# A change to a kernel

A Trainium2 kernel in raw Bass. Each change is traced through the code before it is run; then its result is given, and at the end why.

## The inputs

The reference program's inputs, by name, type and shape:

~~~text
x: float32 [32, 56, 128]
ctx_1024: float32 [32, 1500, 128]
L0_attn_Wq: float32 [128, 128]
L0_attn_Wk: float32 [128, 128]
L0_attn_Wv: float32 [128, 128]
L0_attn_Wa: float32 [128, 16]
L0_attn_Wg: float32 [128, 128]
L0_attn_Wo: float32 [128, 128]
L0_attn_A_log: float32 [16]
L0_attn_dt_bias: float32 [16]
L0_attn_rms_w: float32 [8]
L0_xattn_Wq: float32 [128, 128]
L0_xattn_bq: float32 [128]
L0_xattn_Wk: float32 [128, 128]
L0_xattn_bk: float32 [128]
L0_xattn_Wv: float32 [128, 128]
L0_xattn_bv: float32 [128]
L0_ffn_Wr: float32 [8, 128]
L0_ffn_Wg: float32 [8, 512, 128]
L0_ffn_Wu: float32 [8, 512, 128]
L0_ffn_Wd: float32 [8, 128, 512]
L1_attn_wq: float32 [128, 128]
L1_attn_wk: float32 [128, 128]
L1_attn_wv: float32 [128, 128]
L1_attn_wo: float32 [128, 128]
L1_xattn_Wq: float32 [128, 128]
L1_xattn_bq: float32 [128]
L1_xattn_Wk: float32 [128, 128]
L1_xattn_bk: float32 [128]
L1_xattn_Wv: float32 [128, 128]
L1_xattn_bv: float32 [128]
L1_xattn_Wo: float32 [128, 128]
L1_xattn_bo: float32 [128]
L1_ffn_router_w: float32 [128, 8]
L1_ffn_w1: float32 [8, 128, 512]
L1_ffn_b1: float32 [8, 512]
L1_ffn_w2: float32 [8, 512, 128]
L1_ffn_b2: float32 [8, 128]
L1_ffn_sw1: float32 [128, 512]
L1_ffn_sb1: float32 [512]
L1_ffn_sw2: float32 [512, 128]
L1_ffn_sb2: float32 [128]
~~~

## The kernel

This version passes the check below. Parts that the changes do not touch are left out, as marked.

~~~python
from contextlib import ExitStack
import numpy as np
import concourse.bass as bass
from concourse import mybir
F32 = mybir.dt.float32
F32R = mybir.dt.float32r
ALU = mybir.AluOpType
ACT = mybir.ActivationFunctionType
AX_X = mybir.AxisListType.X
B, L, D = 32, 56, 128
NT = B * L
S = 1500
H, DH = 16, 8
G, HG = 4, 4
# ... lines 15 to 17 left out
ST, SW = 12, S // 12
SB = 500
# ... lines 20 to 64 left out
def spread(ap, axis, n):
    ap = ap.unsqueeze(axis)
    shape = list(ap.shape)
    shape[axis] = n
    return ap.broadcast_to(shape)
# ... lines 70 to 75 left out
    def inc(self, instruction):
        instruction.then_inc(self.sem, 1)
    def wait(self, engine, slot, k=None):
        k = self.per if k is None else k
        engine.wait_ge(self.sem, slot * self.per + (self.CREDIT * self.per + k))
def give(engine, *flows):
    for f in flows:
        engine.sem_inc(f.sem, f.CREDIT * f.per)
# ... lines 84 to 106 left out
def normalize(g, tag):
    nc = g.nc
    with ExitStack() as ctx:
        sem = lambda n: g.semaphore(f"{tag}_{n}")
        sq = ctx.enter_context(nc.sbuf_tensor(f"{tag}_sq", [128, NT], F32))
        sd = ctx.enter_context(nc.sbuf_tensor(f"{tag}_sd", [128, NT], F32))
        mean_done, centred, squared, var_done, logged, rooted, normed = (
            sem(n) for n in ("mean", "centred", "squared", "var", "logged", "rooted", "normed"))
# ... lines 115 to 123 left out
        def _(act):
            for c in range(CH):
                act.wait_ge(centred, c + 1)
                nc.scalar.activation(chunk(sq, c), chunk(g.xn, c), ACT.Square).then_inc(squared, 1)
            for c in range(CH):
                act.wait_ge(var_done, c + 1)
                nc.scalar.activation(chunk(sd, c), g.bank(4 + c)[:, 0:CW], ACT.Ln, bias=g.eps_ln[:, 0:1]).then_inc(logged, 1)
# ... lines 131 to 133 left out
        def _(dve):
            for c in range(CH):
                dve.wait_ge(mean_done, c + 1)
                nc.vector.tensor_tensor(chunk(g.xn, c), chunk(g.xt, c), g.bank(c)[:, 0:CW], ALU.subtract).then_inc(centred, 1)
            for c in range(CH):
                dve.wait_ge(rooted, c + 1)
                nc.vector.tensor_tensor(chunk(g.xn, c), chunk(g.xn, c), chunk(sd, c), ALU.mult).then_inc(normed, 1)
            dve.wait_ge(normed, CH)
def setup(g):
    nc = g.nc
    with ExitStack() as ctx:
# ... lines 145 to 154 left out
        def _(dve):
            dve.wait_ge(loaded, 16 * (2 + len(g.small)))
            for name in ("q", "k"):
                plain, turned = (g.w[f"Rw{name}{t}"][:].rearrange("p (a two) -> p a two", two=2) for t in "TS")
                nc.vector.tensor_scalar(turned[:, :, 0], plain[:, :, 1], -1.0, None, ALU.mult).then_inc(filled, 1)
# ... lines 160 to 165 left out
def retention(g):
    nc, c_ = g.nc, g.c
    with ExitStack() as ctx:
        sem = lambda n: g.semaphore(f"ret_{n}")
        sb = lambda n, s, t=F32: ctx.enter_context(nc.sbuf_tensor(f"ret_{n}", s, t))
# ... lines 171 to 177 left out
        projected, squared, summed, rooted, scaled, copied = (
            sem(n) for n in ("projected", "squared", "summed", "rooted", "scaled", "copied"))
        a_done, v_step, s_step, sums_begun = sem("a_done"), sem("v_step"), sem("s_step"), sem("sums_begun")
        with nc.Block() as block:
            @block.tensor
            def _(pe):
# ... lines 184 to 187 left out
                for c in range(CH):
# ... lines 189 to 191 left out
                    nc.tensor.matmul(g.bank(1)[:, 0:CW], g.w["Wk"][:], chunk(g.xn, c), start=True, stop=True).then_inc(projected, 1)
# ... lines 193 to 195 left out
                    mm.then_inc(summed, 1)
            @block.scalar
            def _(act):
# ... lines 199 to 203 left out
                nc.scalar.activation(t1[:], t1[:], ACT.Ln, bias=1.0).then_inc(s_step, 1)
# ... lines 205 to 208 left out
                nc.scalar.activation(decay[:], t1[:], ACT.Ln, bias=g.eps_alpha[:, 0:1]).then_inc(s_step, 1)
                for c in range(CH):
                    act.wait_ge(projected, c + 1)
                    nc.scalar.activation(sq[:, :, c * CW:(c + 1) * CW], g.ps[:, 0:2, 0:CW], ACT.Square).then_inc(squared, 1)
                    act.wait_ge(summed, c + 1)
                    nc.scalar.activation(sq[:, :, c * CW:(c + 1) * CW], g.ps[:, 2:4, 0:CW], ACT.Sqrt).then_inc(rooted, 1)
                    nc.scalar.copy(chunk(xk[:, 0, :], c), chunk(g.xn, c)).then_inc(copied, 1)
# ... lines 216 to 218 left out
            def _(dve):
                dve.wait_ge(a_done, 1)
                z_in = g.bank(7)[:, 0:PAIRS * H].rearrange("p (a h) -> p a h", h=H)
                nc.vector.tensor_tensor(t0[:], z_in, spread(g.w["dt_bias"][:], 1, PAIRS), ALU.add).then_inc(v_step, 1)
                dve.wait_ge(s_step, 4)
                nc.vector.scalar_tensor_tensor(out=t0[:], in0=t0[:], scalar=0.0, in1=t1[:], op0=ALU.max, op1=ALU.add).then_inc(v_step, 1)
                dve.wait_ge(v_step, 2)
                nc.vector.tensor_tensor(t0[:], t0[:], spread(g.w["A_log"][:], 1, PAIRS), ALU.mult).then_inc(v_step, 1)
                inv, limited = sem("inv"), sem("limited")
                for c in range(CH):
# ... lines 229 to 232 left out
                    nc.vector.reciprocal(r, r).then_inc(inv, 1)
                    dve.wait_ge(inv, c + 1)
                    nc.vector.tensor_tensor(chunk(qt, c), g.bank(0)[:, 0:CW], chunk(sq[:, 0, :], c), ALU.mult)
                    nc.vector.tensor_tensor(chunk(kt, c), g.bank(1)[:, 0:CW], chunk(sq[:, 1, :], c), ALU.mult).then_inc(scaled, 1)
                dve.wait_ge(scaled, CH)
        part = [sb(f"part{u}", [128, 2, 2 * L]) for u in range(2)]
# ... lines 239 to 245 left out
        parted, spreadq, dmade, v_out, v_copied, d_out, exped, masked, scored, weighed, pved, own, reduced = (
            flow(n) for n in ("parted", "spreadq", "dmade", "v_out", "v_copied", "d_out", "exped", "masked", "scored",
                              "weighed", "pved", "own", "reduced"))
        with nc.Block() as block:
            @block.gpsimd
            def _(pool):
                give(pool, spreadq)
                def slot(p, u, h):
                    scored.wait(pool, p - 2)
# ... lines 255 to 260 left out
            def _(pe):
                give(pe, v_out, d_out, scored, pved)
                def slot(p, u, h):
                    parted.wait(pe, p)
                    v_copied.wait(pe, p - 1)
# ... lines 266 to 269 left out
                    exped.wait(pe, p - 1)
                    for k in range(2):
                        mm = nc.tensor.matmul(g.ps[:, 2 + k, 0:CW], c_["after"], dm[u][:, 8 * k:8 * k + 8, :], start=True, stop=True)
# ... lines 273 to 280 left out
                def lag(p, u, h):
                    weighed.wait(pe, p)
                    v_copied.wait(pe, p)
                    own.wait(pe, p - 1)
# ... lines 285 to 293 left out
            def _(act):
                give(act, v_copied, exped)
                def slot(p, u, h):
                    v_out.wait(act, p)
# ... lines 298 to 304 left out
            def _(dve):
                give(dve, parted, dmade, masked, weighed, own, reduced)
                def slot(p, u, h):
                    scored.wait(dve, p - 2)
# ... lines 309 to 312 left out
                def slot2(p, u, h):
                    exped.wait(dve, p)
                    masked.inc(nc.vector.tensor_tensor(ee[u][:], ee[u][:], spread(c_["upto"], 1, H), ALU.mult))
                    masked.wait(dve, p)
                    scored.wait(dve, p)
# ... lines 318 to 320 left out
                def lag(p, u, h):
# ... lines 322 to 325 left out
                    own.wait(dve, p)
# ... lines 327 to 333 left out
        with nc.Block() as block:
            @block.tensor
            def _(pe):
                for c in range(CH):
                    nc.tensor.matmul(g.bank(c)[:, 0:CW], g.w["Wg"][:], chunk(g.xn, c), start=True, stop=True).then_inc(gate_out, 1)
                for c in range(CH):
                    pe.wait_ge(squared2, c + 1)
                    nc.tensor.matmul(g.bank(4 + c)[:, 0:CW], c_["head_mean"], chunk(sq1, c), start=True, stop=True).then_inc(meaned, 1)
# ... lines 342 to 345 left out
            def _(act):
# ... lines 347 to 351 left out
                for c in range(CH):
                    act.wait_ge(meaned, c + 1)
                    nc.scalar.activation(chunk(sq2, c), g.bank(4 + c)[:, 0:CW], ACT.Ln, bias=g.eps_rms[:, 0:1]).then_inc(logged2, 1)
# ... lines 355 to 357 left out
            def _(dve):
                for c in range(CH):
                    dve.wait_ge(rooted2, c + 1)
                    nc.vector.tensor_tensor(chunk(ot, c), chunk(ot, c), chunk(sq2, c), ALU.mult).then_inc(normed2, 1)
                    dve.wait_ge(normed2, c + 1)
                    dve.wait_ge(gated, c + 1)
                    nc.vector.scalar_tensor_tensor(out=chunk(ot, c), in0=chunk(ot, c), scalar=g.w["rms_w"][:, 0:1], in1=chunk(gt, c),
                                                   op0=ALU.mult, op1=ALU.mult).then_inc(gmul, 1)
                for c in range(CH):
                    dve.wait_ge(projected2, c + 1)
                    nc.vector.tensor_tensor(chunk(g.xt, c), chunk(g.xt, c), g.bank(c)[:, 0:CW], ALU.add).then_inc(added, 1)
                dve.wait_ge(added, CH)
def project_back(g, tag, weight, source, bias=None):
    nc = g.nc
    with ExitStack() as ctx:
        projected, added = (g.semaphore(f"{tag}_{n}") for n in ("projected", "added"))
# ... lines 374 to 389 left out
def context_attention(g):
    nc, c_ = g.nc, g.c
    scale = 1.0 / float(np.float32(D) ** 0.5)
    with ExitStack() as ctx:
        sem = lambda n: g.semaphore(f"ctx_{n}")
        flow = lambda n, per=1: Flow(sem(n), per)
        sb = lambda n, s, t=F32: ctx.enter_context(nc.sbuf_tensor(f"ctx_{n}", s, t))
        qq = sb("qq", [128, 2, NT])
        zt = sb("zt", [128, NT])
        q_out, q_done, k_out, k_done = sem("q_out"), sem("q_done"), sem("k_out"), sem("k_done")
        with nc.Block() as block:
            @block.tensor
            def _(pe):
                for c in range(CH):
                    nc.tensor.matmul(g.bank(c)[:, 0:CW], g.w["XWq"][:], chunk(g.xn, c), start=True, stop=True).then_inc(q_out, 1)
                for c in range(CH):
                    pe.wait_ge(q_done, c + 1)
                    nc.tensor.matmul(g.bank(4 + c)[:, 0:CW], g.w["XWkT"][:], chunk(qq[:, 0, :], c), start=True, stop=True).then_inc(k_out, 1)
            @block.vector
            def _(dve):
                for c in range(CH):
                    dve.wait_ge(q_out, c + 1)
                    nc.vector.tensor_scalar(chunk(qq[:, 0, :], c), g.bank(c)[:, 0:CW], g.w["Xbq"][:, 0:1], None, ALU.add).then_inc(q_done, 1)
                dve.wait_ge(q_done, CH)
            @block.scalar
            def _(act):
                for c in range(CH):
                    act.wait_ge(k_out, c + 1)
# ... lines 418 to 420 left out
        ct = [sb(f"ct{k}", [128, 3, SB]) for k in range(2)]
        part = [sb(f"part{u}", [128, 2, 2 * L]) for u in range(2)]
# ... lines 423 to 426 left out
        parted, turned, c_copied, scored, peaked, exped, divided, p_turned, p_copied, pved, z_copied = (
            flow(n, k) for n, k in (("parted", 1), ("turned", 6), ("c_copied", 6), ("scored", 1), ("peaked", 3), ("exped", 1),
                                    ("divided", 2), ("p_turned", 3), ("p_copied", 3), ("pved", 1), ("z_copied", 1)))
        with nc.Block() as block:
# ... lines 431 to 440 left out
            def _(pe):
# ... lines 442 to 467 left out
                def slot2(p, u, h):
                    parted.wait(pe, p)
                    c_copied.wait(pe, p)
                    exped.wait(pe, p - 1)
# ... lines 472 to 480 left out
            def _(act):
                give(act, c_copied, exped)
                def slot(p, u, h):
                    scored.wait(act, p - 1)
# ... lines 485 to 487 left out
                def slot2(p, u, h):
                    peaked.wait(act, p)
                    p_turned.wait(act, p - 2)
                    exped.inc(nc.scalar.activation(pr[u][:].rearrange("p (n s) -> p n s", n=3), g.ps[:, 4:7, 0:SB], ACT.Exp,
                                                   bias=small[:, u, 2:3], scale=scale, accum_out=small[:, u, 3:4]))
                rolled(act, PAIRS, slot, None, slot2)
            @block.vector
            def _(dve):
                give(dve, parted, peaked, divided, p_copied, z_copied)
                def slot(p, u, h):
                    scored.wait(dve, p - 2)
                    parted.inc(nc.vector.tensor_copy(part[u][:], qq[:, :, bass.ds(p * (2 * L), 2 * L)]))
                def lag(p, u, h):
                    exped.wait(dve, p)
# ... lines 502 to 512 left out
                def slot2(p, u, h):
                    scored.wait(dve, p)
                    exped.wait(dve, p - 2)
                    c = g.bank(6)[:, SB + 4:SB + 5]
                    peaked.inc(nc.vector.tensor_reduce(small[:, u, 0:1], g.ps[:, 4:7, 0:SB], mybir.AxisListType.XY, ALU.max))
                    peaked.wait(dve, p, 1)
                    peaked.inc(nc.vector.tensor_tensor(small[:, u, 1:2], small[:, u, 0:1], c, ALU.add))
                    peaked.wait(dve, p, 2)
# ... lines 521 to 524 left out
def choose(g, tag, router, capacity=None):
    nc, c_ = g.nc, g.c
    with ExitStack() as ctx:
        sem = lambda n: g.semaphore(f"{tag}_{n}")
        sb = lambda n: ctx.enter_context(nc.sbuf_tensor(f"{tag}_{n}", [128, TT, E], F32))
        sc, hot1, hot2, rest, tmp, w1, w2, pos1, pos2, scan = (sb(n) for n in ("sc", "hot1", "hot2", "rest", "tmp", "w1", "w2", "pos1", "pos2", "scan"))
        row = ctx.enter_context(nc.sbuf_tensor(f"{tag}_row", [128, 8, TT], F32))
        logits_out, centred, exped, stepped, counted, ready, weights_out, copied, kept = (
            sem(n) for n in ("logits_out", "centred", "exped", "stepped", "counted", "ready", "weights_out", "copied", "kept"))
# ... lines 534 to 536 left out
        with nc.Block() as block:
# ... lines 538 to 553 left out
            def _(act):
                act.wait_ge(centred, 1)
                nc.scalar.activation(sc[:], tmp[:], ACT.Exp).then_inc(exped, 1)
                act.wait_ge(weights_out, 1)
                for k in range(4):
                    n = min(4, TT - 4 * k) * 128
                    nc.scalar.copy(g.ct[:, k * 512:k * 512 + n], g.bank(5 + k if k < 3 else 0)[0:E, 0:n]).then_inc(copied, 1)
                act.wait_ge(copied, 4)
            @block.sync
            def _(sp):
                sp.wait_ge(copied, 4)
                sp.dma_start(g.ct_dram, g.ct[:]).then_inc(kept, 16)
                sp.wait_ge(kept, 16)
            @block.vector
            def _(dve):
# ... lines 569 to 576 left out
                v.tensor_tensor(tmp[:], tiles(0), wide(0), ALU.subtract).then_inc(centred, 1)
                dve.wait_ge(exped, 1)
# ... lines 579 to 619 left out
                v.tensor_tensor(w1[:], w1[:], wide(5), ALU.mult).then_inc(ready, 1)
def experts_relu(g):
    nc, c_ = g.nc, g.c
    UN = CH * FT
    with ExitStack() as ctx:
        sem = lambda n: g.semaphore(f"ffn_{n}")
        flow = lambda n, per=1: Flow(sem(n), per)
        sb = lambda n, s, t=F32: ctx.enter_context(nc.sbuf_tensor(f"ffn_{n}", s, t))
# ... lines 628 to 636 left out
        with nc.Block() as block:
            @block.sync
            def _(sp):
                def slot(e, u, h):
# ... lines 641 to 643 left out
                    sp.dma_start(wd[u][:].rearrange("p (f d) -> p f d", d=D), g.d["FWdT"][e].rearrange("(f p) d -> p f d", p=128)).then_inc(loaded[u], 16)
                    sp.dma_start(cb[u][:], spread(g.ct_dram[e], 0, 128)).then_inc(loaded[u], 16)
# ... lines 646 to 684 left out
            def _(dve):
# ... lines 686 to 698 left out
                for c in range(CH):
                    nc.vector.tensor_tensor(chunk(g.xt, c), chunk(g.xt, c), g.bank(c)[:, 0:CW], ALU.add).then_inc(added, 1)
# ... lines 701 to 704 left out
def causal_attention(g):
    nc, c_ = g.nc, g.c
    scale = DH ** -0.5
    with ExitStack() as ctx:
        sem = lambda n: g.semaphore(f"rot_{n}")
        flow = lambda n, per=1: Flow(sem(n), per)
        sb = lambda n, s, t=F32: ctx.enter_context(nc.sbuf_tensor(f"rot_{n}", s, t))
# ... lines 712 to 715 left out
        q_out, q_read, half, whole, copied = sem("q_out"), sem("q_read"), sem("half"), sem("whole"), sem("copied")
        sums_begun = sem("sums_begun")
        with nc.Block() as block:
            @block.tensor
            def _(pe):
                n = 0
                for c in range(CH):
                    for plain, swapped in (("RwqT", "RwqS"), ("RwkT", "RwkS")):
# ... lines 724 to 726 left out
                        nc.tensor.matmul(g.bank(2 * (n % 2) + 1)[:, 0:CW], g.w[swapped][:], chunk(g.xn, c), start=True, stop=True).then_inc(q_out, 1)
                        n += 1
            @block.scalar
            def _(act):
                nc.scalar.copy(xq[:, 0, :], g.xn[:]).then_inc(copied, 1)
                act.wait_ge(copied, 1)
            @block.vector
            def _(dve):
                n = 0
                for c in range(CH):
                    for to in (qt, kt[:]):
                        dve.wait_ge(q_out, n + 1)
# ... lines 739 to 741 left out
                        nc.vector.tensor_tensor(wide(turned[:, 1, :]), wide(g.bank(2 * (n % 2) + 1)[:, 0:CW]), by("sin"), ALU.mult).then_inc(half, 1)
                        dve.wait_ge(half, n + 1)
                        nc.vector.tensor_tensor(chunk(to, c), turned[:, 0, :], turned[:, 1, :], ALU.add).then_inc(whole, 1)
                        dve.wait_ge(whole, n + 1)
                        n += 1
        part = [sb(f"part{u}", [128, 2, 2 * L]) for u in range(2)]
# ... lines 748 to 754 left out
        parted, spreadk, v_out, v_copied, scored, hidden, peaked, centred, exped, summed, divided, p_turned, p_copied, pved, own, reduced = (
# ... lines 756 to 759 left out
        with nc.Block() as block:
            @block.gpsimd
            def _(pool):
                give(pool, spreadk)
                def slot(p, u, h):
                    scored.wait(pool, p - 2)
# ... lines 766 to 771 left out
            def _(pe):
                give(pe, v_out, scored, p_turned, pved)
                def slot(p, u, h):
                    parted.wait(pe, p)
                    v_copied.wait(pe, p - 1)
# ... lines 777 to 788 left out
                def lag(p, u, h):
# ... lines 790 to 796 left out
                    v_copied.wait(pe, p)
                    own.wait(pe, p - 1)
# ... lines 799 to 809 left out
            def _(act):
                give(act, v_copied, exped, p_copied)
                def slot(p, u, h):
                    v_out.wait(act, p)
# ... lines 814 to 824 left out
            def _(dve):
# ... lines 826 to 829 left out
                def slot(p, u, h):
                    scored.wait(dve, p - 2)
                    parted.inc(nc.vector.tensor_copy(part[u][:], xq[:, :, bass.ds(p * (2 * L), 2 * L)]))
                def slot2(p, u, h):
                    scored.wait(dve, p)
# ... lines 835 to 839 left out
                    peaked.inc(nc.vector.tensor_reduce(st[:, u, 0, :], ss[u][:], AX_X, ALU.max))
                    peaked.wait(dve, p)
                    centred.inc(nc.vector.tensor_tensor(ss[u][:], ss[u][:], spread(st[:, u, 0, :], 2, L), ALU.subtract))
                def lag(p, u, h):
                    exped.wait(dve, p)
                    summed.inc(nc.vector.tensor_reduce(st[:, u, 1, :], ss[u][:], AX_X, ALU.add))
                    summed.wait(dve, p, 1)
                    summed.inc(nc.vector.reciprocal(st[:, u, 2, :], st[:, u, 1, :]))
                    summed.wait(dve, p, 2)
                    p_turned.wait(dve, p - 2)
                    divided.inc(nc.vector.tensor_tensor(pp[u][:, :, 0:L], ss[u][:], spread(st[:, u, 2, :], 2, L), ALU.mult))
                    pved.wait(dve, p)
                    reduced.wait(dve, p - 1)
                    mask = c_["head_in_group"].rearrange("p (n v) -> p v n", v=2)
                    for k in range(2):
                        t = nc.vector.tensor_tensor(om[:, k], g.ps[:, 6:8, k * 2 * L:(k + 1) * 2 * L].rearrange("p v (n i) -> p v n i", i=L),
                                                    spread(mask, 3, L), ALU.mult)
                    own.inc(t)
                    own.wait(dve, p)
                    reduced.inc(nc.vector.tensor_reduce(ot[:, bass.ds(p * (2 * L), 2 * L)].rearrange("p (k i) -> p k i", k=2),
                                                        om[:].rearrange("p k v n i -> p k i (v n)"), AX_X, ALU.add))
                rolled(dve, PAIRS, slot, lag, slot2)
                reduced.wait(dve, PAIRS - 1)
        project_back(g, "roto", g.w["RwoT"][:], ot[:])
def head_attention(g):
    nc, c_ = g.nc, g.c
    scale = DH ** -0.5
    QW = HG * L
    V9 = DH + 1
    PEAKS = 2 * G * 3
    with ExitStack() as ctx:
        sem = lambda n: g.semaphore(f"hat_{n}")
# ... lines 872 to 878 stand in the diff
        vs = [sb(f"vs{u}", [SW, ST, H, V9]) for u in range(2)]
        pb = [sb(f"pb{k}", [SW, H * L]) for k in range(3)]
        tops, top = sb("tops", [128, 2 * G, 3]), sb("top", [128, 2 * G])
# ... lines 882 to 894 stand in the diff
                def slot(p, u, h, keys, maxima, sums):
                    if keys:
                        v_out.wait(sp, p - 2)
                        k_out.wait(sp, p - 2)
                        sp.dma_start(ct[u][:], g.d["ctxT"][p]).then_inc(loaded[u], 16)
                    if maxima:
                        q = p - 1
# ... lines 902 to 915 stand in the diff
                    if t == 0:
                        picked.wait(pe, q - 1)
                        v_copied.wait(pe, q)
                    for n, w in ((0, 3), (3, 1)):
                        for j in range(G):
                            mm = nc.tensor.matmul(g.bank(PV)[32 * j:32 * j + V9 * w, n * L:(n + w) * L],
                                                  vs[u][:, t, HG * j + n:HG * j + n + w, :].rearrange("p h e -> p (h e)"),
                                                  pb[t % 3][:, (HG * j + n) * L:(HG * j + n + w) * L],
                                                  start=(t == 0 and n == 0), stop=(t == ST - 1), skip_group_check=True)
# ... lines 925 to 976 stand in the diff
                        weigh(p - 2, u, ST - 1)
# ... lines 978 to 993 stand in the diff
                    for n in range(2):
                        mm = nc.tensor.matmul(g.bank(c)[:, 0:CW], g.w[f"HWo{n}"][:], chunk(ot[:, n, :], c), start=(n == 0), stop=(n == 1))
# ... lines 996 to 1002 stand in the diff
                            q = p - 2
                            scored.wait(act, q, t + 1)
                            summed.wait(act, *((q, t - 2) if t >= 3 else (q - 1, ST - 2 + t)))
                            exped.inc(nc.scalar.activation(pb[t % 3][:].rearrange("p (n i) -> p n i", n=2), g.ps[0:SW, 2 * (t % 2):2 * (t % 2) + 2, 0:2 * QW],
                                                           ACT.Exp, scale=scale))
                        if maxima and t < 3:
                            v_out.wait(act, p - 1, t + 1)
                            if t == 0:
# ... lines 1011 to 1037 stand in the diff
                v = nc.vector
                v.memset(g.bank(PV), 0.0).then_inc(filled, 1)
                for u in range(2):
                    v.memset(k3[u][96:128].bitcast(F32), 1.0).then_inc(filled, 1)
# ... lines 1042 to 1072 stand in the diff
                        top_out.wait(dve, q - 1)
                        topped.inc(v.tensor_reduce(top[0:2 * L, :], tops[0:2 * L], AX_X, ALU.max))
                    if sums:
                        q = p - 2
                        summed.wait(dve, q)
                        picked.wait(dve, q - 1)
                        own.inc(v.tensor_tensor(om[:], g.bank(PV)[:, 0:3 * L].rearrange("p (h i) -> p h i", h=3),
                                                spread(c_["head_of_three"], 2, L), ALU.mult))
                        own.wait(dve, q)
                        normed.wait(dve, q - 1)
                        picked.inc(v.tensor_reduce(on[:, 0, :], om[:].rearrange("p h i -> p i h"), AX_X, ALU.add))
                        picked.inc(v.tensor_copy(on[:, 1, :], g.bank(PV)[:, 3 * L:4 * L]))
                    if maxima:
                        q = p - 1
# ... lines 1087 to 1098 stand in the diff
                normed.wait(dve, B - 1)
                for c in range(CH):
                    for n in range(2):
                        t = v.tensor_scalar(chunk(ot[:, n, :], c), chunk(ot[:, n, :], c), g.w["Hbv2"][:, n:n + 1], None, ALU.add)
                    t.then_inc(biased, 1)
                for c in range(CH):
                    dve.wait_ge(projected, c + 1)
                    x = chunk(g.xt, c)
                    v.scalar_tensor_tensor(out=x, in0=g.bank(c)[:, 0:CW], scalar=g.w["Hbo"][:, 0:1], in1=x, op0=ALU.add, op1=ALU.add).then_inc(added, 1)
                dve.wait_ge(added, CH)
def staged(engine, n, slot):
    slot(0, 0, 0, True, False, False)
    slot(1, 1, 0, True, True, False)
    with engine.Fori(0, (n - 2) // 2) as turn:
# ... lines 1113 to 1116 left out
def experts_silu(g):
    nc, c_ = g.nc, g.c
    UN = CH * FT
    N = E + 1
    with ExitStack() as ctx:
        sem = lambda n: g.semaphore(f"moe_{n}")
        flow = lambda n, per=1: Flow(sem(n), per)
        sb = lambda n, s, t=F32: ctx.enter_context(nc.sbuf_tensor(f"moe_{n}", s, t))
# ... lines 1125 to 1132 left out
        with nc.Block() as block:
            @block.sync
            def _(sp):
                sp.wait_ge(tenthed, 1)
                sp.dma_start(g.ct9_dram[E:N], tenth[:]).then_inc(kept, 16)
                sp.dma_start(g.ct9_dram[0:E], g.ct[:]).then_inc(kept, 16)
                sp.wait_ge(kept, 32)
                sp.dma_start(cts[:], g.ct9_dram).then_inc(weights_in, 16)
                def slot(e, u, h):
                    down_out.wait(sp, e - 2)
                    sp.dma_start(w1[u][:], g.d["Mw1"][e]).then_inc(loaded[u], 16)
                    sp.dma_start(w2[u][:].rearrange("p (f d) -> p f d", d=D), g.d["Mw2"][e].rearrange("(f p) d -> p f d", p=128)).then_inc(loaded[u], 16)
                    sp.dma_start(b1[u][:], g.d["Mb1"][e]).then_inc(loaded[u], 16)
                    sp.dma_start(cb[u][:], spread(g.ct9_dram[e], 0, 128)).then_inc(loaded[u], 16)
# ... lines 1147 to 1183 left out
            def _(dve):
                nc.vector.memset(tenth[:], 0.1).then_inc(tenthed, 1)
                give(dve, hidden)
                def slot(e, u, h):
                    dve.wait_ge(loaded[u], 64 * h + 64)
                    for j in range(UN):
                        rectified.wait(dve, e, j + 1)
                        down_out.wait(dve, *((e, j - 1) if j >= 2 else (e - 1, UN - 1 + j)))
                        hidden.inc(nc.vector.tensor_tensor(hh[:, j % 2, :], ss[:, j % 4, :], chunk(cb[u], j // FT), ALU.mult))
                rolled(dve, N, slot)
                down_out.wait(dve, N - 1)
                for c in range(CH):
                    nc.vector.tensor_tensor(chunk(g.xt, c), chunk(g.xt, c), g.bank(c)[:, 0:CW], ALU.add).then_inc(added, 1)
# ... lines 1197 to 1200 left out
def padded_heads(a):
    out = np.zeros((2, G, 32, a.shape[1]), a.dtype)
    by_head = a.reshape(G, HG, DH, a.shape[1])
    for i in range(3):
        out[0, :, 9 * i:9 * i + DH] = by_head[:, i]
    out[1, :, 0:DH] = by_head[:, 3]
    return out.reshape(2, 128, a.shape[1])
SMALL = {
    "Wq": ("L0_attn_Wq", lambda a: a), "Wk": ("L0_attn_Wk", lambda a: a), "Wv": ("L0_attn_Wv", lambda a: a),
    "Wa": ("L0_attn_Wa", lambda a: a), "Wg": ("L0_attn_Wg", lambda a: a), "Wo": ("L0_attn_Wo", lambda a: a),
    "A_log": ("L0_attn_A_log", lambda a: np.tile(a, (128, 1))), "dt_bias": ("L0_attn_dt_bias", lambda a: np.tile(a, (128, 1))),
    "FWrT": ("L0_ffn_Wr", lambda a: a.T), "Rrouter": ("L1_ffn_router_w", lambda a: a),
    "RwqT": ("L1_attn_wq", lambda a: a.T), "RwqS": ("L1_attn_wq", lambda a: a.T),
    "RwkT": ("L1_attn_wk", lambda a: a.T), "RwkS": ("L1_attn_wk", lambda a: a.T),
# ... lines 1215 to 1220 stand in the diff
    "Hbo": ("L1_xattn_bo", lambda a: a[:, None]),
    "XWq": ("L0_xattn_Wq", lambda a: a), "XWkT": ("L0_xattn_Wk", lambda a: a.T), "XWv": ("L0_xattn_Wv", lambda a: a),
    "Xbq": ("L0_xattn_bq", lambda a: a[:, None]), "Xbk": ("L0_xattn_bk", lambda a: a[:, None]), "Xbv": ("L0_xattn_bv", lambda a: a[:, None]),
    "rms_w": ("L0_attn_rms_w", lambda a: np.tile(a, H)[:, None]),
}
def layouts(inputs):
    x = {"xT": inputs["x"].reshape(NT, D).T, "consts": constants()[0], "ctx": inputs["ctx_1024"],
         "FWgT": inputs["L0_ffn_Wg"].transpose(0, 2, 1), "FWuT": inputs["L0_ffn_Wu"].transpose(0, 2, 1),
         "FWdT": inputs["L0_ffn_Wd"].transpose(0, 2, 1), "ctxT": inputs["ctx_1024"].transpose(0, 2, 1),
         "Mw1": np.concatenate([inputs["L1_ffn_w1"], inputs["L1_ffn_sw1"][None]]),
         "Mw2": np.concatenate([inputs["L1_ffn_w2"], inputs["L1_ffn_sw2"][None]]),
         "Mb1": np.concatenate([inputs["L1_ffn_b1"], inputs["L1_ffn_sb1"][None]]).reshape(E + 1, FT, 128).transpose(0, 2, 1),
         "Mb2": np.concatenate([inputs["L1_ffn_b2"], inputs["L1_ffn_sb2"][None]])}
# ... lines 1234 to 1236 left out
def decoder(nc, d, out, upto=99):
    g = Shared()
    g.nc, g.d, g.small = nc, d, list(SMALL) + ["Mb2"]
    with ExitStack() as ctx:
        g.semaphores = []
        sb = lambda n, s, t=F32: ctx.enter_context(nc.sbuf_tensor(n, s, t))
        g.xt, g.xn = sb("xt", [128, NT]), sb("xn", [128, NT])
# ... lines 1244 to 1249 left out
        g.bank = lambda k: g.ps[:, k, :]
        g.ct = sb("ct", [E, NT])
# ... lines 1252 to 1280 left out
~~~

## The check

Each version is built for the chip and then run in the instruction-level simulator with its race detector on. The run must end, and the outputs must be finite and agree with the reference within bounds. A version can fail by a data race, a semaphore race, a deadlock, NaN or inf, wrong values, a read of memory that it has not written, or a refusal by the build. The simulator fills memory that was never written with NaN and refuses most reads of bytes that still belong to an earlier tile.

## Change 1, to the kernel above

~~~diff
--- before.py
+++ after.py
@@ -872,7 +872,10 @@
         flow = lambda n, per=1: Flow(sem(n), per)
         sb = lambda n, s, t=F32: ctx.enter_context(nc.sbuf_tensor(f"hat_{n}", s, t))
         ct = [sb(f"ct{u}", [128, S]) for u in range(2)]
-        kh, kl = sb("kh", [128, S], F32R), sb("kl", [128, S], F32R)
+        kf, kl = sb("kf", [128, S]), sb("kl", [128, S], F32R)
+        kh = [sb(f"kh{u}", [128, S], F32R) for u in range(2)]
+        qn = sb("qn", [128, L], F32R)
+        qm = [sb(f"qm{u}", [128, HG, L], F32R) for u in range(2)]
         k3 = [sb(f"k3{u}", [128, G, S], F32R) for u in range(2)]
         q3 = [sb(f"q3{u}", [128, G, QW], F32R) for u in range(2)]
         qf, qs = sb("qf", [96, G, L]), sb("qs", [96, G, L], F32R)
@@ -882,13 +885,15 @@
         om, on, rc = sb("om", [128, 3, L]), sb("on", [128, 2, L]), sb("rc", [128, 2, L])
         ot = sb("ot", [128, 2, NT])
         loaded, placed = ([sem(f"{n}{u}") for u in range(2)] for n in ("loaded", "placed"))
-        (v_out, v_copied, q_out, q_split, q_spread, peak_out, peaked, topped, top_out, shifted, k_out, k_high, k_low,
+        (n_out, n_copied, n_spread, k_full, v_out, v_copied, q_out, q_split, q_spread, peak_out, peaked, topped, top_out, shifted, k_out, k_high, k_low,
          scored, exped, summed, own, picked, sum_out, inverted, normed) = (flow(n, k) for n, k in (
+            ("n_out", 1), ("n_copied", 1), ("n_spread", 1), ("k_full", 3),
             ("v_out", 3), ("v_copied", 3), ("q_out", 1), ("q_split", 3), ("q_spread", 1), ("peak_out", PEAKS), ("peaked", PEAKS),
             ("topped", 1), ("top_out", 1), ("shifted", 1), ("k_out", 3), ("k_high", 3), ("k_low", 3),
             ("scored", ST), ("exped", ST), ("summed", ST), ("own", 1), ("picked", 2), ("sum_out", 1), ("inverted", 1), ("normed", 1)))
         projected, filled, added, biased = sem("projected"), sem("filled"), sem("added"), sem("biased")
-        MISC, PV, PK = 7, 6, 4
+        MISC, PV, PK, LAST = 7, 6, 4, 5
+        peak_of = lambda m: (m % G, (m // G) % 2, m // (2 * G))
         with nc.Block() as block:
             @block.sync
             def _(sp):
@@ -902,14 +907,13 @@
                         k_high.wait(sp, q)
                         k_low.wait(sp, q)
                         scored.wait(sp, q - 2)
-                        peak_out.wait(sp, q - 2)
-                        for n, part in enumerate((kh, kl, kh)):
+                        for n, part in enumerate((kh[1 - u], kl, kh[1 - u])):
                             for j in range(G):
                                 sp.dma_start(k3[1 - u][32 * n:32 * n + 32, j, :].bitcast(F32), part[32 * j:32 * j + 32, :].bitcast(F32)).then_inc(placed[1 - u], 16)
                 staged(sp, B, slot)
             @block.tensor
             def _(pe):
-                give(pe, v_out, q_out, peak_out, top_out, k_out, scored, summed, sum_out)
+                give(pe, n_out, v_out, q_out, peak_out, top_out, k_out, scored, summed, sum_out)
                 pe.wait_ge(filled, 7)
                 def weigh(q, u, t):
                     exped.wait(pe, q, t + 1)
@@ -925,52 +929,57 @@
                     summed.inc(mm)
                 def slot(p, u, h, keys, maxima, sums):
                     for t in range(ST):
+                        if maxima and t < 3:
+                            if t == 0:
+                                k_full.wait(pe, p - 1)
+                            else:
+                                v_copied.wait(pe, p - 1, t)
+                            for n in range(4):
+                                mm = nc.tensor.matmul(g.bank(MISC)[0:SW, n * D:(n + 1) * D], ct[1 - u][:, (4 * t + n) * SW:(4 * t + n + 1) * SW],
+                                                      g.w["HWvT"][:], start=True, stop=True)
+                            v_out.inc(mm)
                         if sums:
                             q = p - 2
                             if t == 0:
+                                q_spread.wait(pe, q)
                                 shifted.wait(pe, q)
-                                q_spread.wait(pe, q)
+                                pe.wait_ge(placed[u], 12 * 16 * h)
                             exped.wait(pe, *((q, t - 1) if t >= 2 else (q - 1, ST - 1 + t)))
                             for j in range(G):
                                 mm = nc.tensor.matmul(g.bank(2 * (t % 2) + j // 2)[0:SW, (j % 2) * QW:(j % 2 + 1) * QW],
                                                       k3[u][:, j, t * SW:(t + 1) * SW], q3[u][:, j, :], start=True, stop=True)
                             scored.inc(mm)
-                        if maxima and t < 3:
+                        if maxima:
                             q = p - 1
                             if t == 0:
-                                k_low.wait(pe, q)
-                                shifted.wait(pe, q - 1)
-                                normed.wait(pe, q - 2)
-                            else:
-                                v_copied.wait(pe, q, t)
-                            for n in range(4):
-                                mm = nc.tensor.matmul(g.bank(MISC)[0:SW, n * D:(n + 1) * D], ct[1 - u][:, (4 * t + n) * SW:(4 * t + n + 1) * SW],
-                                                      g.w["HWvT"][:], start=True, stop=True)
-                            v_out.inc(mm)
+                                n_spread.wait(pe, q)
+                                k_high.wait(pe, q)
+                            for m in (2 * t, 2 * t + 1):
+                                peaked.wait(pe, *((q, m - 1) if m >= 2 else (q - 1, PEAKS - 1 + m)))
+                                if m == 1:
+                                    shifted.wait(pe, q - 1)
+                                    normed.wait(pe, q - 2)
+                                j, r, n = peak_of(m)
+                                peak_out.inc(nc.tensor.matmul(g.bank(PK + m % 2)[0:2 * L, 0:SB], qm[1 - u][32 * j:32 * j + 32, 2 * r:2 * r + 2, :],
+                                                              kh[1 - u][32 * j:32 * j + 32, n * SB:(n + 1) * SB], start=True, stop=True))
                         if maxima and t == 3:
                             v_copied.wait(pe, p - 1, 3)
                             for j in range(G):
                                 mm = nc.tensor.matmul(g.bank(MISC)[0:96, j * L:(j + 1) * L], g.w["HWq3"][:, 96 * j:96 * j + 96],
                                                       g.xn[:, bass.ds((p - 1) * L, L)], start=True, stop=True)
                             q_out.inc(mm)
+                        if keys and t == 5:
+                            q_split.wait(pe, p - 1, 1)
+                            k_full.wait(pe, p - 1)
+                            n_out.inc(nc.tensor.matmul(g.bank(MISC)[:, 0:L], g.w["HWqT"][:], g.xn[:, bass.ds(p * L, L)], start=True, stop=True))
                         if keys and 6 <= t < 9:
                             n = t - 6
                             if n == 0:
                                 pe.wait_ge(loaded[u], 16 * h + 16)
-                                q_split.wait(pe, p - 1, 1)
+                                n_copied.wait(pe, p)
                             else:
-                                k_low.wait(pe, p, n)
+                                k_full.wait(pe, p, n)
                             k_out.inc(nc.tensor.matmul(g.bank(MISC)[:, 0:SB], g.w["HWkT"][:], ct[u][:, n * SB:(n + 1) * SB], start=True, stop=True))
-                        if maxima and t >= 6:
-                            q = p - 1
-                            if t == 6:
-                                q_spread.wait(pe, q)
-                                pe.wait_ge(placed[1 - u], 12 * 16 * (h - 1 + u) + 12 * 16)
-                            for m in range(4 * (t - 6), 4 * (t - 6) + 4):
-                                peaked.wait(pe, *((q, m - 1) if m >= 2 else (q - 1, PEAKS - 1 + m)))
-                                r, n = divmod(m, 3)
-                                peak_out.inc(nc.tensor.matmul(g.bank(PK + m % 2)[0:2 * L, 0:SB], q3[1 - u][0:96, r // 2, (r % 2) * 2 * L:(r % 2 + 1) * 2 * L],
-                                                              k3[1 - u][0:96, r // 2, n * SB:(n + 1) * SB], start=True, stop=True))
                         if sums and t >= 1:
                             weigh(p - 2, u, t - 1)
                     if sums:
@@ -978,16 +987,15 @@
                     if maxima:
                         q = p - 1
                         topped.wait(pe, q)
-                        if keys:
-                            k_low.wait(pe, p)
-                        top_out.inc(nc.tensor.matmul(g.bank(MISC)[96:96 + 2 * G, 0:2 * L], top[0:2 * L, :], c_["minus_ident"][0:2 * L, 0:2 * L],
+                        top_out.inc(nc.tensor.matmul(g.bank(LAST)[96:96 + 2 * G, 0:2 * L], top[0:2 * L, :], c_["minus_ident"][0:2 * L, 0:2 * L],
                                                      start=True, stop=True))
                     if sums:
                         picked.wait(pe, p - 2)
                         if maxima:
                             shifted.wait(pe, p - 1)
-                        nc.tensor.matmul(g.bank(MISC)[:, 0:L], c_["spread_sum"], on[:, 0, :], start=True, stop=True)
-                        sum_out.inc(nc.tensor.matmul(g.bank(MISC)[:, L:2 * L], c_["spread_sum4"], on[:, 1, :], start=True, stop=True))
+                        normed.wait(pe, p - 3)
+                        nc.tensor.matmul(g.bank(LAST)[:, 0:L], c_["spread_sum"], on[:, 0, :], start=True, stop=True)
+                        sum_out.inc(nc.tensor.matmul(g.bank(LAST)[:, L:2 * L], c_["spread_sum4"], on[:, 1, :], start=True, stop=True))
                 staged(pe, B, slot)
                 pe.wait_ge(biased, CH)
                 for c in range(CH):
@@ -996,7 +1004,7 @@
                     mm.then_inc(projected, 1)
             @block.scalar
             def _(act):
-                give(act, v_copied, k_high, exped)
+                give(act, n_copied, v_copied, k_full, exped)
                 def slot(p, u, h, keys, maxima, sums):
                     for t in range(ST):
                         if sums:
@@ -1011,27 +1019,47 @@
                                 summed.wait(act, p - 3)
                             v_copied.inc(nc.scalar.copy(vs[1 - u][:, 4 * t:4 * t + 4, :, 0:DH],
                                                         g.bank(MISC)[0:SW, :].rearrange("p (t h e) -> p t h e", t=4, e=DH)))
+                        if keys and t == 5:
+                            n_out.wait(act, p)
+                            n_spread.wait(act, p - 1)
+                            n_copied.inc(nc.scalar.activation(qn[:], g.bank(MISC)[:, 0:L], ACT.Identity, bias=g.w["Hbq"][:, 0:1]))
                         if keys and 6 <= t < 9:
                             n = t - 6
                             k_out.wait(act, p, n + 1)
-                            if n == 0:
-                                act.wait_ge(placed[1 - u], 12 * 16 * (h - 1 + u) + 12 * 16) if not isinstance(p, int) or p >= 1 else None
-                            k_high.inc(nc.scalar.activation(kh[:, n * SB:(n + 1) * SB], g.bank(MISC)[:, 0:SB], ACT.Identity, bias=g.w["Hbk"][:, 0:1]))
+                            k_low.wait(act, p - 1, n + 1)
+                            k_full.inc(nc.scalar.activation(kf[:, n * SB:(n + 1) * SB], g.bank(MISC)[:, 0:SB], ACT.Identity, bias=g.w["Hbk"][:, 0:1]))
                 staged(act, B, slot)
             @block.gpsimd
             def _(pool):
-                give(pool, q_spread)
+                give(pool, q_spread, n_spread, k_high, k_low)
                 pool.wait_ge(filled, 7)
                 def slot(p, u, h, keys, maxima, sums):
                     if maxima:
                         q = p - 1
+                        q_split.wait(pool, q, 1)
+                        q_split.inc(nc.gpsimd.tensor_copy(qs[:], qf[:]))
+                        q_split.wait(pool, q, 2)
+                        q_split.inc(nc.gpsimd.tensor_tensor(qs[64:96], qf[64:96], qs[64:96].bitcast(F32), ALU.subtract))
                         q_split.wait(pool, q)
                         scored.wait(pool, q - 2)
-                        peak_out.wait(pool, q - 2)
                         for j in range(G):
                             t = nc.gpsimd.tensor_tensor(q3[1 - u][0:96, j, :].rearrange("p (h i) -> p h i", h=HG), spread(qs[:, j, :], 1, HG),
                                                         spread(c_["head_in_group"][0:96], 2, L), ALU.mult)
                         q_spread.inc(t)
+                    if keys:
+                        n_copied.wait(pool, p)
+                        peak_out.wait(pool, p - 2)
+                        n_spread.inc(nc.gpsimd.tensor_tensor(qm[u][:], spread(qn[:], 1, HG), spread(c_["head_in_group"], 2, L), ALU.mult))
+                        if not isinstance(p, int) or p >= 2:
+                            pool.wait_ge(placed[u], 12 * 16 * h)
+                        if not isinstance(p, int) or p >= 1:
+                            pool.wait_ge(placed[1 - u], 12 * 16 * (h + u))
+                        for n in range(3):
+                            cols = slice(n * SB, (n + 1) * SB)
+                            k_full.wait(pool, p, n + 1)
+                            k_high.inc(nc.gpsimd.tensor_copy(kh[u][:, cols], kf[:, cols]))
+                            k_high.wait(pool, p, n + 1)
+                            k_low.inc(nc.gpsimd.tensor_tensor(kl[:, cols], kf[:, cols], kh[u][:, cols].bitcast(F32), ALU.subtract))
                 staged(pool, B, slot)
             @block.vector
             def _(dve):
@@ -1042,31 +1070,20 @@
                     v.memset(q3[u][96:128].bitcast(F32), 0.0).then_inc(filled, 1)
                     v.memset(vs[u][:, :, :, DH:V9], 1.0).then_inc(filled, 1)
                 dve.wait_ge(filled, 7)
-                give(dve, q_split, peaked, topped, shifted, k_low, own, picked, inverted, normed)
+                give(dve, q_split, peaked, topped, shifted, own, picked, inverted, normed)
                 def slot(p, u, h, keys, maxima, sums):
-                    if maxima:
+                    for m in range(PEAKS if maxima else 0):
                         q = p - 1
-                        q_out.wait(dve, q)
-                        q_split.inc(v.tensor_tensor(qf[:], g.bank(MISC)[0:96, 0:G * L].rearrange("p (g i) -> p g i", g=G),
-                                                    spread(g.w["Hbq3"][0:96, :], 2, L), ALU.add))
-                        q_spread.wait(dve, q - 1)
-                        q_split.wait(dve, q, 1)
-                        q_split.inc(v.tensor_copy(qs[:], qf[:]))
-                        q_split.wait(dve, q, 2)
-                        q_split.inc(v.tensor_tensor(qs[64:96], qf[64:96], qs[64:96].bitcast(F32), ALU.subtract))
-                    for t in range(6, ST):
-                        if keys and t < 9:
-                            n = t - 6
-                            k_high.wait(dve, p, n + 1)
-                            k_low.inc(v.scalar_tensor_tensor(out=kl[:, n * SB:(n + 1) * SB], in0=g.bank(MISC)[:, 0:SB], scalar=g.w["Hbk"][:, 0:1],
-                                                             in1=kh[:, n * SB:(n + 1) * SB].bitcast(F32), op0=ALU.add, op1=ALU.subtract))
-                        if maxima:
-                            for m in range(4 * (t - 6), 4 * (t - 6) + 4):
-                                peak_out.wait(dve, p - 1, m + 1)
-                                if m == 0:
-                                    topped.wait(dve, p - 2)
-                                r, n = divmod(m, 3)
-                                peaked.inc(v.tensor_reduce(tops[0:2 * L, r, n:n + 1], g.bank(PK + m % 2)[0:2 * L, 0:SB], AX_X, ALU.max))
+                        if m == 8:
+                            q_out.wait(dve, q)
+                            q_spread.wait(dve, q - 1)
+                            q_split.inc(v.tensor_tensor(qf[:], g.bank(MISC)[0:96, 0:G * L].rearrange("p (g i) -> p g i", g=G),
+                                                        spread(g.w["Hbq3"][0:96, :], 2, L), ALU.add))
+                        peak_out.wait(dve, q, m + 1)
+                        if m == 0:
+                            topped.wait(dve, q - 1)
+                        j, r, n = peak_of(m)
+                        peaked.inc(v.tensor_reduce(tops[0:2 * L, 2 * j + r, n:n + 1], g.bank(PK + m % 2)[0:2 * L, 0:SB], AX_X, ALU.max))
                     if maxima:
                         q = p - 1
                         peaked.wait(dve, q)
@@ -1087,12 +1104,12 @@
                         top_out.wait(dve, q)
                         scored.wait(dve, q - 2)
                         shifted.inc(v.tensor_tensor(q3[1 - u][96:96 + 2 * G].rearrange("p g (c i) -> p (g c) i", c=2),
-                                                    spread(g.bank(MISC)[96:96 + 2 * G, 0:2 * L], 1, 2 * G),
+                                                    spread(g.bank(LAST)[96:96 + 2 * G, 0:2 * L], 1, 2 * G),
                                                     spread(c_["own_chunk"][96:96 + 2 * G], 2, 2 * L), ALU.mult))
                     if sums:
                         q = p - 2
                         sum_out.wait(dve, q)
-                        inverted.inc(v.reciprocal(rc[:], g.bank(MISC)[:, 0:2 * L].rearrange("p (n i) -> p n i", n=2)))
+                        inverted.inc(v.reciprocal(rc[:], g.bank(LAST)[:, 0:2 * L].rearrange("p (n i) -> p n i", n=2)))
                         inverted.wait(dve, q)
                         normed.inc(v.tensor_tensor(ot[:, :, bass.ds(q * L, L)], on[:], rc[:], ALU.mult))
                 staged(dve, B, slot)
@@ -1215,6 +1232,7 @@
     "RwvT": ("L1_attn_wv", lambda a: a.T), "RwoT": ("L1_attn_wo", lambda a: a.T),
     "HWq3": ("L1_xattn_Wq", lambda a: np.repeat(a.T.reshape(D, G, 1, 32), 3, axis=2).reshape(D, G * 96)),
     "Hbq3": ("L1_xattn_bq", lambda a: np.tile(a.reshape(G, 32).T, (4, 1))),
+    "HWqT": ("L1_xattn_Wq", lambda a: a.T), "Hbq": ("L1_xattn_bq", lambda a: a[:, None]),
     "HWkT": ("L1_xattn_Wk", lambda a: a.T), "Hbk": ("L1_xattn_bk", lambda a: a[:, None]), "HWvT": ("L1_xattn_Wv", lambda a: a.T),
     "Hbv2": ("L1_xattn_bv", lambda a: padded_heads(a[:, None])[:, :, 0].T),
     "HWo0": ("L1_xattn_Wo", lambda a: padded_heads(a.T)[0]), "HWo1": ("L1_xattn_Wo", lambda a: padded_heads(a.T)[1]),
~~~

### Trace

1. Hunks in order.
- Buffers: `kh` becomes two F32R buffers; `kf` (F32), `qn` and two `qm` (F32R) are new.
- Semaphores: `n_out`, `n_copied`, `n_spread` and `k_full` are new; `LAST = 5` and `peak_of` appear.
- sync: DMAs read `kh[1 - u]`, and the `peak_out` wait goes.
- tensor: V products move before the scores; peaks run two per t from t=0 on 32-row operands; `n_out` is added at t=5; the top and sum products move from bank 7 to bank 5.
- scalar: copies `qn` and `kf`.
- gpsimd: takes the q split, makes `qm`, and splits `kf` into `kh` and `kl`.
- vector: loses both splits and reads peaks in the new order, with the q bias at m=8.
- SMALL: `HWqT`, `Hbq`.

2. Space. Growth is 12000 B for K, 224 for `qn`, 1792 for `qm` and 516 for weights, 14532 B per partition. The printed buffers of this function come to about 135.6 KB of roughly 208 KiB. The globals are partly left out, so the total cannot be formed.

3. Bank 5 is both `PK + 1` and `LAST`. Can a peak overwrite an unread top or sum? In slot p with q=p-1, m=1 waits `shifted.wait(pe, q - 1)` and `normed.wait(pe, q - 2)`. These cover slot p-1's last readers of bank 5. At p=1 both rest on credit; at p=2 they ask for shifted 0 and normed -1, which no slot produces; at p=31 for shifted 29 and normed 28. In the other direction, `top_out` waits `topped`, which follows `peaked.wait(dve, q)`, so all 24 reads are over. The sum product waits `shifted.wait(pe, p - 1)` and `normed.wait(pe, p - 3)`. In slot 33 there is no maxima part, but slot 32 already waited on shifted 31. Closed by these waits.

4. Peaks alternate banks 4 and 5 and now come from different row tiles: m=0 has j=0 and m=2 has j=2, both in bank 4. The Trainium skill's PSUM page makes unordered writes of different row tiles of one tiling mode into one bank and quadrant collide. Matmul m waits `peaked` count m-1, so reduction m-2 is complete, and therefore matmul m-2 too. m=0 asks for count 23 of the previous slot, covering m=22, the last in bank 4; m=1 asks for 24. The banks are serialized.

5. Bank 7 in slot p. V at t=0 waits `k_full.wait(pe, p - 1)`, the last reader of the slot before; t=1 and 2 wait `v_copied`. `q_out` at t=3 waits `v_copied` 3. `n_out` at t=5 waits `q_split.wait(pe, p - 1, 1)`. K chunk 0 at t=6 waits `n_copied.wait(pe, p)`, chunks 1 and 2 wait `k_full`. In slot 0, `n_out` passes on credit. No bank 7 access is left unordered.

6. `kh`, `kl` and `kf` lifetimes. Gpsimd in slot p writes `kh[u]`; old readers are peaks, DMAs and gpsimd's own `k_low` subtract of p-2. The code waits `peak_out.wait(pool, p - 2)` and `placed[u] >= 12 * 16 * h`. At p=2, u=0, h=1 the latter is 192, exactly the twelve DMAs of q=0. `kl` was read for p-1: `placed[1 - u] >= 192 * (h + u)`. At p=1 this is placed[0]=192; at p=2 placed[1]=192; at p=31 (h=15, u=1) it is 192*16=3072 on placed[0], q=0,2,...,30. The next DMAs on either semaphore need later `k_high` and `k_low`, so no other increment can satisfy the wait early. `kf` is rewritten after `k_low.wait(act, p - 1, n + 1)`, and k_low follows k_high by a gpsimd wait.

7. `k3` and `q3`. Peaks no longer read them, so dropping the `peak_out` waits in sync and gpsimd leaves `scored.wait(..., q - 2)` covering the remaining reader. Scores at t=0 wait `q_spread`, `shifted` and `placed[u] >= 192h`; q=p-2 is use number h of that buffer. The tail calls of `staged` are left out; the printed opening calls give h=p//2.

8. `q_split` now has increments from two engines. Can a wait be met by the wrong one? Vector makes count 1; gpsimd waits for it, makes 2, waits, makes 3, then waits for the full count before `q_spread`. Vector's count 1 of the next q follows `q_spread.wait(dve, q - 1)`. The chain is total. The same wait protects `qf` and `qs`; the old vector code had it before the `qs` copy, and now gpsimd inherits it through count 1.

9. `qn` and `qm`. Scalar writes `qn` after `n_spread.wait(act, p - 1)`; gpsimd reads after `n_copied`. `qm[u]` is rewritten after `peak_out` p-2. Peaks read `qm[1 - u]` after `n_spread.wait(pe, q)` and `kh[1 - u]` after `k_high.wait(pe, q)`. New and moved flows all appear in a `give`: `n_out` on tensor, `n_copied` and `k_full` on scalar, and `n_spread`, `k_high`, `k_low` on gpsimd.

10. Deadlock. Vector handles m 0 to 7, then at m=8 waits `q_out`. Tensor issues peaks 0 to 7 by t=3, then `q_out`, so that wait is met. Tensor's m=10 needs nine reductions, the last of which follows the q bias; `n_out` comes after and needs `q_split` count 1 and `k_full` of p-1. Scalar's t=5 exp needs the t=5 scores, issued earlier in that trip. Gpsimd in slot p needs `q_split` (t=3), `n_copied` (t=5), `k_full` (t=6 to 8) and placed p-1; sync in slot p supplies the last from k_low p-1 and scored p-3, both earlier slots. Tensor's first waits in slot p reach only results of slot p-1. No cycle in slots 0, 1, 2 or the tail.

11. Operands. Peak operands start at partitions 0, 32, 64, 96, which the Trainium skill's TensorE page allows; output is 112 partitions by 500 columns, inside one bank. Gpsimd touches only SBUF. Its F32R outputs from F32 follow an existing form, the `q3` product. If gpsimd's copy did not round as F32R, the low parts would vanish; the Trainium skill does not say how it rounds.

12. Values. `peak_of` gives j in 0..3, r in 0..1, n in 0..2: each triple once in 24. Writing `tops[..., 2 * j + r, n]` equals the old index, old r//2 being j. `qm` columns 2r, 2r+1 are the same two heads. Peaks are now one product of rounded q and k rather than three terms, but they only set the shift, which enters numerator and denominator alike. `HWqT` and `Hbq` use the K row layout, matching `kh` rows 32j.

13. No fault stands. The riskiest new access is the shared bank 5, closed by the `shifted` and `normed` waits at m=1; next is `kh`/`kl` reuse, closed by the two `placed` waits. What stays open is the gpsimd rounding and build rules for the 32-row F32R products. The forecast is a pass.

Verdict before the run: it passes the check (chance of passing: 80 in 100).

### Result

The version passed the check.

## Why change 1 passed

A near version failed with a data race:

~~~text
RaceCondition: Single-core race (core 0)
READ(hat_q30) without proper synchronization with prior op WRITE(hat_q30) which is Pool instruction #79, but this READ is only synchronized with Pool instructions through #76.
Prior Instruction I-5721 :  PL TensorTensor wait:S[hat_scored]>=12 out=[dt.float32r@hat_q30_set:[[896, 96], [1, 224]]] in=[dt.float32r@hat_qs_set:[[224, 96], [0, 4], [1, 56]], dt.float32@constants_set+1080:[[1599, 96], [1, 4], [0, 56]]] op=AluOpType.mult 
[cut]
~~~

From that version to this one:

~~~diff
--- before.py
+++ after.py
@@ -942,4 +942,5 @@
                             q = p - 2
                             if t == 0:
+                                q_spread.wait(pe, q)
                                 shifted.wait(pe, q)
                                 pe.wait_ge(placed[u], 12 * 16 * h)
~~~

The place most easily broken is the score product's read of `q3[u]`. Two engines fill that buffer for one `q`: Pool writes `q3[1 - u][0:96, j, :]` and increments `q_spread`, and the vector engine writes rows from 96 and increments `shifted`. The old code waited on `q_spread` before the scores and again at t=6 before the peaks. The change deletes the peak wait, because peaks now read `qm` and `kh`. That leaves `q_spread.wait(pe, q)` as the only wait that puts the t=0 scores after Pool's product.

The near version lacks exactly that line. `shifted` gives no substitute: the vector engine waits for `q_spread` only at `q - 1`. `placed[u]` follows `k_high` and `k_low`, not the product.

The message agrees. Its prior instruction I-5721 is a Pool multiply of `hat_qs_set` with `constants_set` into `hat_q30_set`, numbered #79, while the READ is ordered only through Pool #76. The part shown does not print the reader, but in the printed function only the score matmul reads `q3`; #76 is likely the last `kl` subtract of the opening slot, reached through `placed`.

The deciding rule comes from the message, backed by the skill's statement that engines synchronise only through semaphores.

The trace in hindsight. The forecast was right. Step 7 decided it: "Scores at t=0 wait `q_spread`, `shifted` and `placed[u] >= 192h`" names the missing line, though without saying that nothing else orders Pool's product.

Step 11 is false in "F32R outputs from F32 follow an existing form, the `q3` product": that product reads F32R `qs` with F32 constants, as the message prints, whereas `kh` is copied from F32 alone. The recounted sums hold: 14532 B, 192, 3072, the 24 peak triples.

Steps 3, 7 and 10 rest on the left-out tail of `staged`; step 2 could form no total. The pass settles the doubts on build rules and space, and shows that Pool's F32R split is accurate enough in the simulator; chip rounding is not run.

To carry over. When a change moves one consumer off a buffer that two engines fill, check that each remaining consumer is still ordered after both fills, by waits on both fillers' semaphores or by a chain of waits that reaches them; one filler's semaphore covers the other only if its own waits reach the same slot.
